# A change to a kernel

A Trainium2 kernel in Tile. Each change is traced through the code before it is run; then its result is given, and at the end why.

## The kernel

This version passes the check below. Lines that stand in the diff are not repeated here, as marked.

~~~python
from contextlib import ExitStack
import concourse.bass as bass
import concourse.tile as tile
from concourse import mybir
from concourse.bass import ts
from concourse.masks import make_identity
from concourse._compat import with_exitstack
F32 = mybir.dt.float32
BF16 = mybir.dt.bfloat16
I32 = mybir.dt.int32
U32 = mybir.dt.uint32
AF = mybir.ActivationFunctionType
ALU = mybir.AluOpType
AX = mybir.AxisListType
PSUM = bass.MemoryType.PSUM
P = 128
L = 256
TB = 512
NSEQ = TB // L
NTT = TB // P
NGR = 2
SL = 256
BIG = 3.0e38
RSQRT = float(0x5F3759DF)
@with_exitstack
def tile_layers(
    ctx: ExitStack,
    tc: tile.TileContext,
    xT: bass.AP,
    wvT: bass.AP,
    bv: bass.AP,
    woT: bass.AP,
    bo: bass.AP,
    w_x: bass.AP,
    w_dt: bass.AP,
    b_dt: bass.AP,
    a_log: bass.AP,
    d_skip: bass.AP,
    w_so: bass.AP,
    b_so: bass.AP,
    gate_w: bass.AP,
    w1: bass.AP,
    w2: bass.AP,
    outT: bass.AP,
):
    nc = tc.nc
    NTOK = xT.shape[1]
    NE, _, FF = w1.shape
    NFC = FF // P
    R = w_dt.shape[0]
    NS = a_log.shape[1]
    GT = NTOK // NGR
    GB = GT // TB
# ... lines 54 to 87 stand in the diff
    bdt_s = load("bdt_s", [P, 1], b_dt, nc.scalar)
    na_s = load("na_s", [P, NS], a_log, nc.scalar)
    dsk_s = load("dsk_s", [P, 1], d_skip, nc.scalar)
    wso_s = load("wso_s", [P, P], w_so, nc.scalar)
# ... lines 92 to 106 stand in the diff
        channel_multiplier=-1,
    )
    rank = const.tile([P, GN, NE], F32, tag="rank", name="rank")
    for e in range(NE):
        nc.gpsimd.memset(rank[:, :, e : e + 1], float(NE - e))
    tcarry = filled("tcarry", [P, NE, GN], 1.0)
    nc.gpsimd.memset(tcarry[:, :, 0:1], 0.0)
    tileno = const.tile([1, NJ, NE], F32, tag="tileno", name="tileno")
    nc.gpsimd.iota(
# ... lines 116 to 153 stand in the diff
    nc.vector.tensor_copy(bow, bo_s.to_broadcast([P, P]))
    matmul(pb[:, 0:P], bvw, wo_s, True, False)
    matmul(pb[:, 0:P], bow, ident, False, True)
# ... lines 157 to 175 stand in the diff
        )
        for _ in range(3):
# ... lines 178 to 241 stand in the diff
        ohs, tops = [], []
        for i in range(2):
            top, at, oh = small(f"top{i}", 1), small(f"at{i}", 1), small(f"oh{i}")
            nc.vector.tensor_reduce(top, lg, AX.X, ALU.max)
            nc.vector.tensor_tensor(oh, lg, wide(top), ALU.is_equal)
            nc.vector.tensor_tensor(oh, oh, rank, ALU.mult)
            nc.vector.tensor_reduce(at, oh, AX.X, ALU.max)
            nc.vector.tensor_tensor(oh, rank, wide(at), ALU.is_equal)
            if i == 0:
                rest = small("rest")
                nc.vector.scalar_tensor_tensor(rest, oh, -BIG, lg, ALU.mult, ALU.add)
                lg = rest
            ohs.append(oh)
# ... lines 255 to 265 stand in the diff
            cum.rearrange("p e t -> p (e t)"), tcarry.rearrange("p e t -> p (e t)"),
            tot.rearrange("p e t -> p (e t)"), 0.0, ALU.mult, ALU.add,
        )
        ni = by_expert("ni", 1, I32)
        nc.vector.tensor_scalar(ni, cum[:, :, GN - 1 : GN], float(SL - 1), None, ALU.add)
        nc.vector.tensor_scalar(ni, ni, 8, None, ALU.arith_shift_right)
        nt, ends = by_expert("nt", 1), by_expert("ends", 1)
        nc.vector.tensor_copy(nt, ni)
        nc.vector.tensor_tensor_scan(
# ... lines 275 to 329 stand in the diff
            e = nc.sync.value_load(s["eji"][0:1, j : j + 1], min_val=0, max_val=NE - 1)
            w1t = fp.tile([P, FF], F32, tag="w1t", name=f"w1t{n}")
            nc.sync.dma_start(out=w1t, in_=w1[bass.ds(e, 1)].rearrange("o d f -> d (o f)"))
            w2t = fp.tile([P, NFC, P], F32, tag="w2t", name=f"w2t{n}")
# ... lines 334 to 542 stand in the diff
    from concourse.bass_utils import run_bass_kernel_spmd
    a = {k.removeprefix("L0_"): np.asarray(v) for k, v in inputs.items()}
    x = a["attn_a_x"]
    b, l, d = x.shape
    heads = 16
    wv = a["attn_a_w_in"].reshape(heads, 3, d // heads, d)[:, 2].reshape(d, d)
    bv = a["attn_a_b_in"].reshape(heads, 3, d // heads)[:, 2].reshape(d, 1)
    laid = {
        "xT": x.reshape(b * l, d).T,
        "wvT": wv.T,
        "bv": bv,
        "woT": a["attn_a_w_out"].T,
        "bo": a["attn_a_b_out"].reshape(d, 1),
        "w_x": a["attn_b_W_x"],
        "w_dt": a["attn_b_W_dt"],
        "b_dt": a["attn_b_b_dt"].reshape(d, 1),
        "a_log": a["attn_b_A_log"],
        "d_skip": a["attn_b_D"].reshape(d, 1),
        "w_so": a["attn_b_W_out"],
        "b_so": a["attn_b_b_out"].reshape(d, 1),
        "gate_w": a["ffn_gate_w"],
        "w1": a["ffn_w1"],
        "w2": a["ffn_w2"],
    }
    nc = bacc.Bacc("TRN2", target_bir_lowering=False, num_devices=1)
    arrays, args = {}, []
    for name, v in laid.items():
        v = np.ascontiguousarray(v)
        arrays[f"in_{name}"] = v
        args.append(
            nc.dram_tensor(f"in_{name}", v.shape, mybir.dt.from_np(v.dtype), kind="ExternalInput").ap()
        )
    args.append(nc.dram_tensor("out_T", (d, b * l), F32, kind="ExternalOutput").ap())
    with tile.TileContext(nc) as tc:
        tile_layers(tc, *args)
    r = run_bass_kernel_spmd(nc, [arrays], core_ids=[0])
    return np.ascontiguousarray(r.results[0]["out_T"].T).reshape(b, l, d)
~~~

## The check

Each version is built for the chip and then run in the instruction-level simulator with its race detector on. The run must end, and the outputs must be finite and agree with the reference within bounds. A version can fail by a data race, a semaphore race, a deadlock, NaN or inf, wrong values, a read of memory that it has not written, or a refusal by the build. The simulator fills memory that was never written with NaN and refuses most reads of bytes that still belong to an earlier tile. Tile gives a tile its slot at its first write; tiles of one tag take their slots in the order in which the code first writes them, while other ready work may be reordered; a deadlock over slots is found when the kernel is built.

## Change 1, to the kernel above

~~~diff
--- before.py
+++ after.py
@@ -54,34 +54,32 @@
     GN = GT // P
     NJ = (2 * GT + NE * (SL - 1)) // SL
     SC = SL // P
+    W = P + 1
+    NSL = NJ * SL
     const = ctx.enter_context(tc.tile_pool(name="const", bufs=1))
     res = ctx.enter_context(tc.tile_pool(name="res", bufs=2))
     wk = ctx.enter_context(tc.tile_pool(name="wk", bufs=2))
-    sm = ctx.enter_context(tc.tile_pool(name="sm", bufs=1))
+    sm = ctx.enter_context(tc.tile_pool(name="sm", bufs=2))
     fp = ctx.enter_context(tc.tile_pool(name="fp", bufs=3))
     sp = ctx.enter_context(tc.tile_pool(name="sp", bufs=2))
-    ps_h = ctx.enter_context(tc.tile_pool(name="ps_h", bufs=2, space=PSUM))
-    ps_y = ctx.enter_context(tc.tile_pool(name="ps_y", bufs=1, space=PSUM))
-    ps_t = ctx.enter_context(tc.tile_pool(name="ps_t", bufs=2, space=PSUM))
-    ps_b = ctx.enter_context(tc.tile_pool(name="ps_b", bufs=2, space=PSUM))
-    ps_s = ctx.enter_context(tc.tile_pool(name="ps_s", bufs=1, space=PSUM))
+    ps = ctx.enter_context(tc.tile_pool(name="ps", bufs=1, space=PSUM))
     def matmul(out, lhsT, rhs, start=True, stop=True):
         nc.tensor.matmul(out=out, lhsT=lhsT, rhs=rhs, start=start, stop=stop)
-    def bank(pool, tag, name, shape=(P, TB)):
-        return pool.tile(list(shape), F32, tag=tag, name=name)
+    def bank(tag, name, shape=(P, TB)):
+        return ps.tile(list(shape), F32, tag=tag, name=name)
     def load(name, shape, src, engine):
         t = const.tile(shape, F32, tag=name, name=name)
         engine.dma_start(out=t, in_=src)
         return t
+    def load_x(b):
+        t = wk.tile([P, TB], F32, tag="xT", name=f"xT_{b}", bufs=4)
+        nc.sync.dma_start(out=t, in_=xT[:, ts(b, TB)])
+        return t
     wv_s = load("wv_s", [P, P], wvT, nc.scalar)
     wo_s = load("wo_s", [P, P], woT, nc.scalar)
+    xT_s = {b: load_x(b) for b in range(4)}
     bv_s = load("bv_s", [P, 1], bv, nc.scalar)
     bo_s = load("bo_s", [P, 1], bo, nc.scalar)
-    xT_s = []
-    for b in range(NTOK // TB):
-        t = wk.tile([P, TB], F32, tag="xT", name=f"xT_{b}", bufs=3)
-        nc.sync.dma_start(out=t, in_=xT[:, ts(b, TB)])
-        xT_s.append(t)
     gw_s = load("gw_s", [P, NE], gate_w, nc.scalar)
     wx_s = load("wx_s", [P, R + 2 * NS], w_x, nc.scalar)
     wdt_s = load("wdt_s", [R, P], w_dt, nc.scalar)
@@ -92,15 +90,17 @@
     bso_s = load("bso_s", [P, 1], b_so, nc.scalar)
     ident = const.tile([P, P], F32, tag="ident", name="ident")
     make_identity(nc, ident)
-    def filled(name, shape, value, dtype=F32, engine=None):
+    def filled(name, shape, value, dtype=F32):
         t = const.tile(shape, dtype, tag=name, name=name)
-        (engine or nc.gpsimd).memset(t, value)
+        nc.gpsimd.memset(t, value)
         return t
-    one_c = filled("one_c", [P, 1], 1.0)
-    lneps = filled("lneps", [P, 1], 13.815510557964274)
-    ones_l = filled("ones_l", [P, L], 1.0)
+    ones_d = filled("ones_d", [P, P], 1.0 / P)
+    blank = filled("blank", [P, SC, W], 0.0)
+    nc.gpsimd.iota(
+        blank[:, :, P : P + 1].bitcast(U32), pattern=[[0, SC], [0, 1]], base=2 * GT,
+        channel_multiplier=0,
+    )
     onesb = filled("onesb", [P, P], 1.0, BF16)
-    ones_d = filled("ones_d", [P, P], 1.0 / P)
     before = const.tile([P, P], BF16, tag="before", name="before")
     nc.gpsimd.affine_select(
         out=before, in_=onesb, pattern=[[1, P]], compare_op=ALU.is_gt, fill=0.0, base=0,
@@ -116,38 +116,42 @@
         tileno, pattern=[[1, NJ], [0, NE]], base=0, channel_multiplier=0,
         allow_small_or_imprecise_dtypes=True,
     )
-    sel = const.tile([96, 2 * NS, P], BF16, tag="sel", name="sel")
-    for q in range(3):
-        nc.vector.tensor_copy(
-            sel[32 * q : 32 * q + 32],
-            ident[:32, :32].unsqueeze(2).to_broadcast([32, 2 * NS, P]),
+    goal = const.tile([P, 2, GN], U32, tag="goal", name="goal")
+    nc.gpsimd.iota(goal, pattern=[[1, 2], [2 * P, GN]], base=0, channel_multiplier=2)
+    one_c = filled("one_c", [P, 1], 1.0)
+    lneps = filled("lneps", [P, 1], 13.815510557964274)
+    ones_l = filled("ones_l", [P, L], 1.0)
+    decay = []
+    for i in range(2):
+        t = const.tile([P, 2, NSEQ, L], F32, tag=f"decay{i}", name=f"decay{i}")
+        nc.gpsimd.memset(t[:, :, :, 0:1], 0.0)
+        decay.append(t)
+    slots = [
+        [tc.dram_tile([NSL, W], F32, name=f"slots{k}_{g}") for k in range(2)] for g in range(NGR)
+    ]
+    ys = [tc.dram_tile([2 * GT, P], F32, name=f"ys_{g}") for g in range(NGR)]
+    def clear(g, k):
+        nc.sync.dma_start(
+            out=slots[g][k - 1].rearrange("(j p c) w -> p j (c w)", p=P, c=SC),
+            in_=blank.rearrange("p c w -> p (c w)").unsqueeze(1).to_broadcast([P, NJ, SC * W]),
         )
-    ZW = NJ * SC * P // 16
-    zero = filled("zero", [P, ZW], 0.0)
-    slots, yslots = [], []
-    for g in range(NGR):
-        s = tc.dram_tile([NJ * SL, P], F32, name=f"slots_{g}")
-        view = s.rearrange("(p r) d -> p (r d)", p=P)
-        for k in range(16):
-            nc.gpsimd.dma_start(out=view[:, ts(k, ZW)], in_=zero)
-        slots.append(s)
-        yslots.append(tc.dram_tile([NJ * SL, P], F32, name=f"yslots_{g}"))
-    pt = bank(ps_t, "t", "wvt_p")
+    clear(0, 1)
+    pt = bank("t", "wvt_p")
     nc.tensor.transpose(pt[:, 0:P], wv_s, ident)
     wv_t = wk.tile([P, P], F32, tag="wtmp", name="wv_t")
     nc.vector.tensor_copy(wv_t, pt[:, 0:P])
-    pw = bank(ps_t, "t", "watt_p")
+    pw = bank("h", "watt_p")
     matmul(pw[:, 0:P], wv_t, wo_s)
     wvo = wk.tile([P, P], F32, tag="wtmp", name="wvo")
     nc.vector.tensor_copy(wvo, pw[:, 0:P])
     centre = wk.tile([P, P], F32, tag="wtmp", name="centre")
-    nc.vector.tensor_tensor(centre, ident, ones_d, ALU.subtract)
-    pw = bank(ps_t, "t", "wcen_p")
+    nc.gpsimd.tensor_tensor(centre, ident, ones_d, ALU.subtract)
+    pw = bank("t", "wcen_p")
     matmul(pw[:, 0:P], centre, wvo)
     iw = const.tile([P, 2, P], F32, tag="iw", name="iw")
-    nc.vector.tensor_copy(iw[:, 0, :], ident)
+    nc.gpsimd.tensor_copy(iw[:, 0, :], ident)
     nc.vector.tensor_copy(iw[:, 1, :], pw[:, 0:P])
-    pb = bank(ps_t, "t", "batt_p")
+    pb = bank("h", "batt_p")
     bvw = wk.tile([P, P], F32, tag="wtmp", name="bvw")
     nc.vector.tensor_copy(bvw, bv_s.to_broadcast([P, P]))
     bow = wk.tile([P, P], F32, tag="wtmp", name="bow")
@@ -157,19 +161,20 @@
     batt = const.tile([P, P], F32, tag="batt", name="batt")
     nc.vector.tensor_copy(batt, pb[:, 0:P])
     st = [dict() for _ in range(NGR)]
-    def rows(g, tag, bufs=None):
-        return res.tile([P, GN, P], F32, tag=tag, name=f"{tag}_{g}", bufs=bufs)
+    for g in range(NGR):
+        st[g]["x"] = res.tile([P, GN, P], F32, tag="x", name=f"x_{g}")
+        st[g]["stats"] = res.tile([P, GN, 6], F32, tag="stats", name=f"stats_{g}")
+    def rows(tag, name):
+        return res.tile([P, GN, P], F32, tag=tag, name=name, bufs=3)
     def rstd_of(stats, n, name):
-        def small(tag, dtype=F32):
-            return sm.tile([P, n], dtype, tag=f"{tag}{n}", name=f"{tag}_{name}", bufs=2)
-        mean, d, m2, v = small("mean"), small("dif"), small("m2"), small("var")
-        nc.vector.tensor_tensor(mean, stats[:, :, 1], stats[:, :, 4], ALU.add)
-        nc.vector.tensor_scalar(mean, mean, 0.5, None, ALU.mult)
+        def small(tag):
+            return sm.tile([P, n], F32, tag=f"{tag}{n}", name=f"{tag}_{name}")
+        mean, d, v = small("mean"), small("dif"), small("var")
         nc.vector.tensor_tensor(d, stats[:, :, 1], stats[:, :, 4], ALU.subtract)
-        nc.vector.tensor_tensor(m2, stats[:, :, 2], stats[:, :, 5], ALU.add)
+        nc.vector.tensor_tensor(v, stats[:, :, 2], stats[:, :, 5], ALU.add)
         nc.vector.scalar_tensor_tensor(d, d, 0.25, d, ALU.mult, ALU.mult)
-        nc.vector.tensor_scalar(m2, m2, 1.0 / P, 1e-5, ALU.mult, ALU.add)
-        nc.vector.tensor_tensor(v, m2, d, ALU.add)
+        nc.vector.tensor_scalar(v, v, 1.0 / P, 1e-5, ALU.mult, ALU.add)
+        nc.vector.tensor_tensor(v, v, d, ALU.add)
         r, t = small("rstd"), small("rt")
         nc.vector.tensor_scalar(
             r.bitcast(I32), v.bitcast(I32), -0.5, RSQRT, ALU.mult, ALU.add
@@ -178,64 +183,80 @@
             nc.vector.tensor_tensor(t, r, r, ALU.mult)
             nc.vector.scalar_tensor_tensor(t, t, -0.5, v, ALU.mult, ALU.mult)
             nc.vector.scalar_tensor_tensor(r, t, 1.5, r, ALU.add, ALU.mult)
-        return mean, r
-    def normalize(out, x, stats, lo, n, name):
+        nc.vector.tensor_tensor(mean, stats[:, :, 1], stats[:, :, 4], ALU.add)
+        nc.vector.scalar_tensor_tensor(mean, mean, -0.5, r, ALU.mult, ALU.mult)
+        return r, mean
+    def statistics(g, lo, n):
         for t in range(lo, lo + n):
-            nc.vector.bn_stats(out=stats[:, t, :], in_=x[:, t, :])
-        mean, r = rstd_of(stats[:, lo : lo + n, :], n, name)
+            nc.vector.bn_stats(out=st[g]["stats"][:, t, :], in_=st[g]["x"][:, t, :])
+    def normalize(out, g, lo, n, r, m):
         for t in range(n):
-            nc.vector.tensor_scalar(
-                out[:, lo + t, :], x[:, lo + t, :], mean[:, t : t + 1], r[:, t : t + 1],
-                ALU.subtract, ALU.mult,
+            nc.scalar.activation(
+                out[:, t, :], st[g]["x"][:, lo + t, :], AF.Identity,
+                bias=m[:, t : t + 1], scale=r[:, t : t + 1],
             )
-    def transposed(x, lo, name):
-        pt = bank(ps_t, "t", name)
+    def transposed(x, lo, tag, name):
+        pt = bank(tag, name)
         for t in range(NTT):
             nc.tensor.transpose(pt[:, ts(t, P)], x[:, lo + t, :], ident)
         return pt
-    def attention(g, b):
+    def attention(g, half):
         s = st[g]
-        if b == 0:
-            s["x"], s["xn"] = rows(g, "x"), rows(g, "xn")
-            s["stats"] = res.tile([P, GN, 6], F32, tag="stats", name=f"stats_{g}")
-        xt = xT_s[g * GB + b]
+        n = 2 * NTT
+        lo = half * n
         pas = []
-        for k in range(NTT // 2):
-            pa = bank(ps_h, "h", f"pa_{g}_{b}_{k}", [P, 2, 2, P])
-            for i in range(2):
-                matmul(pa[:, i], xt[:, ts(2 * k + i, P)], iw)
+        for i in range(2):
+            b = g * GB + 2 * half + i
+            if b + 4 < NTOK // TB and b not in xT_s:
+                xT_s[b] = load_x(b)
+            xt = xT_s.pop(b)
+            pa = bank("BC"[i], f"pa_{b}", [P, NTT, 2, P])
+            for t in range(NTT):
+                matmul(pa[:, t], xt[:, ts(t, P)], iw)
             pas.append(pa)
-        sts = sm.tile([P, NTT, 6], F32, tag="sts", name=f"sts_{g}_{b}", bufs=2)
-        for t in range(NTT):
-            nc.vector.bn_stats(out=sts[:, t, :], in_=pas[t // 2][:, t % 2, 0, :])
-        _, r = rstd_of(sts, NTT, f"a{g}_{b}")
-        lo = b * NTT
-        for t in range(NTT):
-            x = s["x"][:, lo + t, :]
+            if b + 4 < NTOK // TB:
+                xT_s[b + 4] = load_x(b + 4)
+        yield
+        sts = sm.tile([P, n, 6], F32, tag="sts", name=f"sts_{g}_{half}")
+        for t in range(n):
+            nc.vector.bn_stats(out=sts[:, t, :], in_=pas[t // NTT][:, t % NTT, 0, :])
+        r, _ = rstd_of(sts, n, f"a{g}_{half}")
+        for t in range(n):
             nc.vector.scalar_tensor_tensor(
-                x, pas[t // 2][:, t % 2, 1, :], r[:, t : t + 1], batt, ALU.mult, ALU.add
+                s["x"][:, lo + t, :], pas[t // NTT][:, t % NTT, 1, :], r[:, t : t + 1], batt,
+                ALU.mult, ALU.add,
             )
-        for k in range(NTT // 2):
-            x = s["x"][:, lo + 2 * k : lo + 2 * k + 2, :]
-            nc.vector.tensor_tensor(x, x, pas[k][:, :, 0, :], ALU.add)
-        gate(g, b, 1)
-    def gate(g, b, k):
+        for i in range(2):
+            x = s["x"][:, lo + i * NTT : lo + (i + 1) * NTT, :]
+            nc.vector.tensor_tensor(x, x, pas[i][:, :, 0, :], ALU.add)
+        yield
+        yield from gate(g, half, 1)
+    def gate(g, half, k):
         s = st[g]
-        if b == 0:
+        n = 2 * NTT
+        lo = half * n
+        if half == 0:
             s["lg"] = res.tile([P, GN, NE], F32, tag="lg", name=f"lg{k}_{g}")
-        lo = b * NTT
-        normalize(s["xn"], s["x"], s["stats"], lo, NTT, f"f{k}_{g}_{b}")
-        pt = transposed(s["xn"], lo, f"xnT{k}_{g}_{b}")
-        xnT = wk.tile([P, TB], F32, tag="xnT", name=f"xnTs{k}_{g}_{b}")
-        nc.scalar.copy(xnT, pt)
-        lp = bank(ps_b, "bc", f"lp{k}_{g}_{b}", [P, NTT, NE])
-        for t in range(NTT):
-            matmul(lp[:, t, :], xnT[:, ts(t, P)], gw_s)
-        nc.scalar.copy(s["lg"][:, lo : lo + NTT, :], lp)
+            s["xn"] = rows("u", f"xn{k}_{g}")
+        statistics(g, lo, n)
+        r, m = rstd_of(s["stats"][:, lo : lo + n, :], n, f"f{k}_{g}_{half}")
+        for i in range(2):
+            at = lo + i * NTT
+            normalize(s["xn"][:, at : at + NTT, :], g, at, NTT, r[:, ts(i, NTT)], m[:, ts(i, NTT)])
+            yield
+            pt = transposed(s["xn"], at, "t", f"xnT{k}_{g}_{half}_{i}")
+            xnT = wk.tile([P, TB], F32, tag="xnT", name=f"xnTs{k}_{g}_{half}_{i}")
+            nc.scalar.copy(xnT, pt)
+            yield
+            lp = bank("t", f"lp{k}_{g}_{half}_{i}", [P, NTT, NE])
+            for t in range(NTT):
+                matmul(lp[:, t, :], xnT[:, ts(t, P)], gw_s)
+            nc.vector.tensor_copy(s["lg"][:, at : at + NTT, :], lp)
+            yield
     def route(g, k):
         s = st[g]
         def small(tag, width=NE, dtype=F32):
-            return sm.tile([P, GN, width], dtype, tag=tag, name=f"{tag}{k}_{g}", bufs=2)
+            return sm.tile([P, GN, width], dtype, tag=tag, name=f"{tag}{k}_{g}")
         def wide(t):
             return t.to_broadcast([P, GN, NE])
         lg = s["lg"]
@@ -255,11 +276,15 @@
             tops.append(top)
         both = small("both", dtype=BF16)
         nc.vector.tensor_tensor(both, ohs[0], ohs[1], ALU.add)
-        pc = bank(ps_b, "bc", f"pc{k}_{g}", [P, 2, GN, NE])
+        pc = bank("s", f"pc{k}_{g}", [P, 2, GN, NE])
         matmul(pc[:, 0], before, both)
         matmul(pc[:, 1], onesb, both)
+        yield
+        p1, p2 = small("p1", 1), small("p2", 1)
+        nc.vector.tensor_tensor(p2, tops[1], tops[0], ALU.subtract)
+        nc.scalar.activation(p2, p2, AF.Exp)
         def by_expert(tag, width=GN, dtype=F32):
-            return sm.tile([P, NE, width], dtype, tag=tag, name=f"{tag}{k}_{g}", bufs=2)
+            return sm.tile([P, NE, width], dtype, tag=tag, name=f"{tag}{k}_{g}")
         tot, cum = by_expert("tot"), by_expert("cum")
         nc.vector.tensor_copy(tot, pc[:, 1].rearrange("p t e -> p e t"))
         nc.vector.tensor_tensor_scan(
@@ -275,55 +300,66 @@
             ends.rearrange("p e o -> p (e o)"), ones_l[:, :NE],
             nt.rearrange("p e o -> p (e o)"), 0.0, ALU.mult, ALU.add,
         )
-        over = sm.tile([1, NJ, NE], F32, tag="over", name=f"over{k}_{g}", bufs=2)
-        nc.vector.tensor_tensor(
-            over, ends[0:1].rearrange("p e o -> p o e").to_broadcast([1, NJ, NE]), tileno, ALU.is_le
-        )
-        ej = sm.tile([1, NJ], F32, tag="ej", name=f"ej{k}_{g}", bufs=2)
-        nc.vector.tensor_reduce(ej, over, AX.X, ALU.add)
-        eji = sm.tile([1, NJ], I32, tag="eji", name=f"eji{k}_{g}", bufs=2)
-        nc.vector.tensor_scalar(eji, ej, float(NE - 1), None, ALU.min)
-        s["eji"] = eji
-        nc.vector.tensor_tensor(ends, ends, nt, ALU.subtract)
+        starts = by_expert("starts", 1)
+        nc.vector.tensor_tensor(starts, ends, nt, ALU.subtract)
         nc.vector.tensor_tensor(cum, cum, tot, ALU.subtract)
         off = by_expert("off")
         nc.vector.scalar_tensor_tensor(
-            off, ends.to_broadcast([P, NE, GN]), float(SL), cum, ALU.mult, ALU.add
+            off, starts.to_broadcast([P, NE, GN]), float(SL), cum, ALU.mult, ALU.add
         )
         slot = small("slot")
         nc.vector.tensor_tensor(slot, pc[:, 0], off.rearrange("p e t -> p t e"), ALU.add)
-        idx = []
+        s["idx"] = []
         for i in range(2):
             m, f, u = small("m"), small("sf", 1), small(f"idx{i}", 1, U32)
             nc.vector.tensor_tensor(m, ohs[i], slot, ALU.mult)
             nc.vector.tensor_reduce(f, m, AX.X, ALU.add)
             nc.vector.tensor_copy(u, f)
-            idx.append(u)
-        s["idx"] = idx
-        p1, p2 = small("p1", 1), small("p2", 1)
-        nc.vector.tensor_tensor(p2, tops[1], tops[0], ALU.subtract)
-        nc.scalar.activation(p2, p2, AF.Exp)
+            s["idx"].append(u)
         nc.vector.tensor_scalar(p1, p2, 1.0, None, ALU.add)
         nc.vector.reciprocal(p1, p1)
         nc.vector.tensor_tensor(p2, p2, p1, ALU.mult)
         s["p"] = (p1, p2)
-    def dispatch(g, k):
+        yield
+        over = sm.tile([1, NJ, NE], F32, tag="over", name=f"over{k}_{g}")
+        ej = sm.tile([1, NJ], F32, tag="ej", name=f"ej{k}_{g}")
+        s["eji"] = sm.tile([1, NJ], I32, tag="eji", name=f"eji{k}_{g}")
+        def tile_experts():
+            nc.vector.tensor_tensor(
+                over, ends[0:1].rearrange("p e o -> p o e").to_broadcast([1, NJ, NE]), tileno,
+                ALU.is_le,
+            )
+            nc.vector.tensor_reduce(ej, over, AX.X, ALU.add)
+            nc.vector.tensor_scalar(s["eji"], ej, float(NE - 1), None, ALU.min)
+        key = f"in{k}_{g}"
+        for b in range(GB):
+            lo = b * NTT
+            for i in range(2):
+                r = wk.tile([P, NTT, W], F32, tag="row", name=f"row{k}_{g}_{b}_{i}", bufs=4)
+                nc.vector.tensor_tensor(
+                    r[:, :, 0:P], s["xn"][:, lo : lo + NTT, :],
+                    s["p"][i][:, lo : lo + NTT, :].to_broadcast([P, NTT, P]), ALU.mult,
+                )
+                nc.vector.tensor_copy(
+                    r[:, :, P : P + 1].bitcast(U32), goal[:, i, lo : lo + NTT].unsqueeze(2)
+                )
+                for t in range(NTT):
+                    inst = nc.gpsimd.indirect_dma_start(
+                        out=slots[g][k - 1],
+                        out_offset=bass.IndirectOffsetOnAxis(ap=s["idx"][i][:, lo + t, :], axis=0),
+                        in_=r[:, t, :],
+                        in_offset=None,
+                    )
+                    tc.declare_no_dep(inst.ins, group=key, reason="a slot has one token")
+                    tc.add_to_no_dep_group(key, inst.ins)
+                    if t % 2:
+                        yield
+            if b == 0:
+                tile_experts()
+    def experts(g, k, alone):
         s = st[g]
-        key = f"scatter{k}_{g}"
-        for t in range(GN):
-            for i in range(2):
-                inst = nc.gpsimd.indirect_dma_start(
-                    out=slots[g],
-                    out_offset=bass.IndirectOffsetOnAxis(ap=s["idx"][i][:, t, :], axis=0),
-                    in_=s["xn"][:, t, :],
-                    in_offset=None,
-                )
-                tc.declare_no_dep(inst.ins, group=key, reason="a slot has one token")
-                tc.add_to_no_dep_group(key, inst.ins)
-    def experts(g, k):
-        s = st[g]
-        xin = slots[g].rearrange("(j p c) d -> j p c d", p=P, c=SC)
-        yout = yslots[g].rearrange("(j p c) d -> j p c d", p=P, c=SC)
+        xin = slots[g][k - 1].rearrange("(j p c) w -> j p c w", p=P, c=SC)
+        key = f"out{k}_{g}"
         live = {}
         def fetch(j):
             n = f"{k}_{g}_{j}"
@@ -334,209 +370,329 @@
             nc.sync.dma_start(
                 out=w2t, in_=w2[bass.ds(e, 1)].rearrange("o (c p) d -> p (o c) d", p=P)
             )
-            xs = fp.tile([P, SC, P], F32, tag="xs", name=f"xs{n}")
+            xs = fp.tile([P, SC, W], F32, tag="xs", name=f"xs{n}", bufs=5)
             nc.sync.dma_start(out=xs, in_=xin[j])
             live[j] = dict(w1=w1t, w2=w2t, xs=xs)
         def enter(j):
             v, n = live[j], f"{k}_{g}_{j}"
-            pt = bank(ps_t, "t", f"xsT{n}", [P, SL])
+            pt = bank("t", f"xsT{n}", [P, SL])
             for c in range(SC):
-                nc.tensor.transpose(pt[:, ts(c, P)], v["xs"][:, c, :], ident)
-            v["xsT"] = fp.tile([P, SL], F32, tag="xsT", name=f"xsTs{n}")
-            nc.vector.tensor_copy(v["xsT"], pt)
-        def up(j):
+                nc.tensor.transpose(pt[:, ts(c, P)], v["xs"][:, c, 0:P], ident)
+            v["xsT"] = fp.tile([P, SL], F32, tag="xsT", name=f"xsTs{n}", bufs=2)
+            if alone:
+                nc.vector.tensor_copy(v["xsT"], pt)
+            else:
+                nc.scalar.copy(v["xsT"], pt)
+        def up(j, half):
             v, n = live[j], f"{k}_{g}_{j}"
-            v["h"] = []
-            for half in range(NFC // 2):
-                ph = bank(ps_h, "h", f"ph{n}_{half}", [P, 2, SL])
-                for i in range(2):
-                    matmul(ph[:, i], v["w1"][:, ts(2 * half + i, P)], v["xsT"])
-                h = fp.tile([P, 2, SL], F32, tag="h", name=f"h{n}_{half}", bufs=4)
+            if half == 0:
+                v["h"] = fp.tile([P, NFC, SL], F32, tag="h", name=f"h{n}", bufs=2)
+            if not alone:
+                ph = bank("h", f"ph{n}_{half}", [P, 2, SL])
+            elif half == 0:
+                v["ph"] = bank("BC"[j % 2], f"ph{n}", [P, NFC, SL])
+                ph = v["ph"][:, 0:2]
+            else:
+                ph = v["ph"][:, 2:4]
+            for i in range(2):
+                matmul(ph[:, i], v["w1"][:, ts(2 * half + i, P)], v["xsT"])
+            h = v["h"][:, 2 * half : 2 * half + 2]
+            if alone and half:
+                nc.vector.tensor_scalar(h, ph, 0.0, None, ALU.max)
+            else:
                 nc.scalar.activation(h, ph, AF.Relu)
-                v["h"].append(h)
-        def down(j):
+        def down(j, half):
             v, n = live[j], f"{k}_{g}_{j}"
-            py = bank(ps_y, "y", f"py{n}", [P, SL])
-            for c in range(NFC):
-                matmul(py, v["w2"][:, c, :], v["h"][c // 2][:, c % 2], c == 0, c == NFC - 1)
-            v["yT"] = fp.tile([P, SL], F32, tag="yT", name=f"yT{n}")
-            nc.scalar.copy(v["yT"], py)
+            if half == 0:
+                v["py"] = bank("y", f"py{n}", [P, SL])
+            for c in (2 * half, 2 * half + 1):
+                matmul(v["py"], v["w2"][:, c, :], v["h"][:, c], c == 0, c == NFC - 1)
+            if half:
+                v["yT"] = fp.tile([P, SL], F32, tag="yT", name=f"yT{n}", bufs=2)
+                nc.scalar.copy(v["yT"], v["py"])
         def leave(j):
             v, n = live.pop(j), f"{k}_{g}_{j}"
-            pt = bank(ps_t, "t", f"yr{n}", [P, SC, P])
+            pt = bank("t" if not alone else "h", f"yr{n}", [P, SC, P])
             for c in range(SC):
                 nc.tensor.transpose(pt[:, c], v["yT"][:, ts(c, P)], ident)
             yr = fp.tile([P, SC, P], F32, tag="yr", name=f"yrs{n}")
-            nc.vector.tensor_copy(yr, pt)
-            nc.sync.dma_start(out=yout[j], in_=yr)
+            if alone:
+                nc.vector.tensor_copy(yr, pt)
+            else:
+                nc.scalar.copy(yr, pt)
+            for c in range(SC):
+                inst = nc.gpsimd.indirect_dma_start(
+                    out=ys[g],
+                    out_offset=bass.IndirectOffsetOnAxis(
+                        ap=v["xs"][:, c, P : P + 1].bitcast(U32), axis=0
+                    ),
+                    in_=yr[:, c, :],
+                    in_offset=None,
+                    bounds_check=2 * GT - 1,
+                    oob_is_err=False,
+                )
+                tc.declare_no_dep(inst.ins, group=key, reason="a row has one slot")
+                tc.add_to_no_dep_group(key, inst.ins)
         fetch(0)
         fetch(1)
         enter(0)
-        for j in range(NJ + 1):
+        up(0, 0)
+        yield
+        up(0, 1)
+        yield
+        for j in range(NJ):
             if j + 2 < NJ:
                 fetch(j + 2)
             if j + 1 < NJ:
                 enter(j + 1)
-            if j < NJ:
-                up(j)
+            yield
             if j >= 1:
                 leave(j - 1)
-            if j < NJ:
-                down(j)
-    def combine(g, k, b):
-        s = st[g]
-        for t in range(b * NTT, b * NTT + NTT):
-            x = s["x"][:, t, :]
-            for i in range(2):
-                y = wk.tile([P, P], F32, tag="yg", name=f"yg{k}_{g}_{t}_{i}", bufs=8)
-                nc.gpsimd.indirect_dma_start(
-                    out=y,
-                    out_offset=None,
-                    in_=yslots[g],
-                    in_offset=bass.IndirectOffsetOnAxis(ap=s["idx"][i][:, t, :], axis=0),
-                )
-                nc.vector.scalar_tensor_tensor(
-                    x, y, s["p"][i][:, t, :], x, ALU.mult, ALU.add
-                )
+            yield
+            if j + 1 < NJ:
+                up(j + 1, 0)
+            yield
+            down(j, 0)
+            yield
+            if j + 1 < NJ:
+                up(j + 1, 1)
+            yield
+            down(j, 1)
+            yield
+        leave(NJ - 1)
+        yield
+    def collect(g, k, b):
+        y = wk.tile([P, NTT, 2, P], F32, tag="yy", name=f"yy{k}_{g}_{b}")
+        nc.sync.dma_start(
+            out=y.rearrange("p t i d -> p t (i d)"),
+            in_=ys[g].rearrange("(t p i) d -> p t (i d)", p=P, i=2)[
+                :, b * NTT : (b + 1) * NTT
+            ],
+        )
+        x = st[g]["x"][:, b * NTT : (b + 1) * NTT, :]
+        nc.vector.tensor_tensor(x, x, y[:, :, 0, :], ALU.add)
+        nc.vector.tensor_tensor(x, x, y[:, :, 1, :], ALU.add)
+    sel = const.tile([96, 2 * NS, P], BF16, tag="sel", name="sel")
+    def mixer_weights():
+        for q in range(3):
+            nc.gpsimd.tensor_copy(
+                sel[32 * q : 32 * q + 32],
+                ident[:32, :32].unsqueeze(2).to_broadcast([32, 2 * NS, P]),
+            )
+        nc.scalar.activation(na_s, na_s, AF.Exp)
+        nc.vector.tensor_scalar(ha_s, na_s, -0.5, None, ALU.mult)
+        nc.vector.tensor_scalar(na_s, na_s, -1.0, None, ALU.mult)
+        pt = bank("t", "wxr_p")
+        nc.tensor.transpose(pt[0:R, 0:P], wx_s[:, 0:R], ident)
+        wxr = wk.tile([R, P], F32, tag="wtmp", name="wxr")
+        nc.vector.tensor_copy(wxr, pt[0:R, 0:P])
+        pw = bank("t", "wd_p")
+        matmul(pw[:, 0:P], wxr, wdt_s)
+        nc.vector.tensor_copy(wd_s, pw[:, 0:P])
+        nc.vector.tensor_scalar(wsd_s, wso_s, dsk_s, None, ALU.mult)
+        nc.vector.tensor_scalar(wso_s, wso_s, 0.5, None, ALU.mult)
     ha_s = const.tile([P, NS], F32, tag="ha_s", name="ha_s")
-    nc.scalar.activation(na_s, na_s, AF.Exp)
-    nc.vector.tensor_scalar(ha_s, na_s, -0.5, None, ALU.mult)
-    nc.vector.tensor_scalar(na_s, na_s, -1.0, None, ALU.mult)
-    pt = bank(ps_t, "t", "wxr_p")
-    nc.tensor.transpose(pt[0:R, 0:P], wx_s[:, 0:R], ident)
-    wxr = wk.tile([R, P], F32, tag="wtmp", name="wxr")
-    nc.vector.tensor_copy(wxr, pt[0:R, 0:P])
-    pw = bank(ps_t, "t", "wd_p")
-    matmul(pw[:, 0:P], wxr, wdt_s)
     wd_s = const.tile([P, P], F32, tag="wd_s", name="wd_s")
-    nc.vector.tensor_copy(wd_s, pw[:, 0:P])
     wsd_s = const.tile([P, P], F32, tag="wsd_s", name="wsd_s")
-    nc.vector.tensor_scalar(wsd_s, wso_s, dsk_s, None, ALU.mult)
-    nc.vector.tensor_scalar(wso_s, wso_s, 0.5, None, ALU.mult)
-    decay = []
-    for i in range(3):
-        t = const.tile([P, NSEQ, L], F32, tag=f"decay{i}", name=f"decay{i}")
-        nc.gpsimd.memset(t[:, :, 0:1], 0.0)
-        decay.append(t)
     def before_ssm(g):
         s = st[g]
-        def wide(tag, bufs=1):
-            return sp.tile([P, GB, TB], F32, tag=tag, name=f"{tag}_{g}", bufs=bufs)
-        s["u"], s["delta"], s["pieces"] = wide("u", 2), wide("delta", 2), []
-        z = wide("z")
-        lt = s["xn"].rearrange("p (b t) d -> p b (t d)", b=GB)
         for b in range(GB):
-            lo = b * NTT
-            normalize(s["xn"], s["x"], s["stats"], lo, NTT, f"s_{g}_{b}")
-            pt = transposed(s["xn"], lo, f"uT_{g}_{b}")
-            u = s["u"][:, b, :]
-            nc.scalar.copy(u, pt)
-            dp = bank(ps_t, "t", f"dp_{g}_{b}")
-            matmul(dp, wd_s, u)
-            nc.scalar.activation(s["delta"][:, b, :], dp, AF.Relu, bias=bdt_s)
-            nc.scalar.activation(z[:, b, :], dp, AF.Abs, bias=bdt_s)
-            bc = bank(ps_b, "bc", f"bcr_{g}_{b}", [2 * NS, TB])
-            matmul(bc, wx_s[:, R : R + 2 * NS], u)
-            pcs = sp.tile([96, TB], BF16, tag="pieces", name=f"pieces_{g}_{b}", bufs=GB + 2)
-            r1 = sp.tile([2 * NS, TB], F32, tag="r1", name=f"r1_{g}_{b}", bufs=1)
-            p2 = sp.tile([2 * NS, TB], BF16, tag="p2", name=f"p2_{g}_{b}", bufs=1)
-            nc.scalar.copy(pcs[0:32], bc)
-            nc.vector.tensor_tensor(r1, bc, pcs[0:32], ALU.subtract)
-            nc.scalar.copy(p2, r1)
-            nc.vector.tensor_tensor(pcs[64:96], r1, p2, ALU.subtract)
-            nc.scalar.copy(pcs[32:64], p2)
-            s["pieces"].append(pcs)
-        nc.scalar.activation(z, z, AF.Exp, scale=-1.0)
-        nc.scalar.activation(lt, z, AF.Ln, bias=one_c)
-        d = s["delta"]
-        nc.gpsimd.tensor_tensor(d, d, lt, ALU.add)
-        nc.vector.tensor_scalar(lt, z, 1.0, -1.0, ALU.add, ALU.add)
-        nc.gpsimd.tensor_tensor(z, z, lt, ALU.subtract)
-        nc.gpsimd.tensor_tensor(d, d, z, ALU.add)
-    def ssm(g, b):
+            collect(g, 1, b)
+            statistics(g, b * NTT, NTT)
+            yield
+        r, m = rstd_of(s["stats"], GN, f"s_{g}")
+        u_all = rows("u", f"u_{g}")
+        s["u"] = u_all.rearrange("p (b t) d -> p b (t d)", b=GB)
+        s["delta"] = sp.tile([P, GB, TB], F32, tag="delta", name=f"delta_{g}")
+        s["pieces"] = []
+        yield
+        for b2 in range(GB // 2):
+            z = sp.tile([P, 2, TB], F32, tag="z", name=f"z_{g}_{b2}", bufs=1)
+            lt = sp.tile([P, 2, TB], F32, tag="lt", name=f"lt_{g}_{b2}", bufs=1)
+            for i in range(2):
+                b = 2 * b2 + i
+                lo = b * NTT
+                xn = wk.tile([P, NTT, P], F32, tag="xnT", name=f"xns_{g}_{b}")
+                normalize(xn, g, lo, NTT, r[:, lo : lo + NTT], m[:, lo : lo + NTT])
+                yield
+                pt = transposed(xn, 0, "t", f"uT_{g}_{b}")
+                u = s["u"][:, b, :]
+                nc.scalar.copy(u, pt)
+                yield
+                dp = bank("t", f"dp_{g}_{b}")
+                matmul(dp, wd_s, u)
+                nc.scalar.activation(s["delta"][:, b, :], dp, AF.Relu, bias=bdt_s)
+                nc.scalar.activation(z[:, i, :], dp, AF.Abs, bias=bdt_s)
+                yield
+                bc = bank("t", f"bcr_{g}_{b}", [2 * NS, TB])
+                matmul(bc, wx_s[:, R : R + 2 * NS], u)
+                pcs = sp.tile([96, TB], BF16, tag="pieces", name=f"pieces_{g}_{b}", bufs=GB + 2)
+                r1 = sp.tile([2 * NS, TB], F32, tag="r1", name=f"r1_{g}_{b}", bufs=1)
+                p2 = sp.tile([2 * NS, TB], BF16, tag="p2", name=f"p2_{g}_{b}", bufs=1)
+                nc.scalar.copy(pcs[0:32], bc)
+                nc.vector.tensor_tensor(r1, bc, pcs[0:32], ALU.subtract)
+                nc.scalar.copy(p2, r1)
+                nc.vector.tensor_tensor(pcs[64:96], r1, p2, ALU.subtract)
+                nc.scalar.copy(pcs[32:64], p2)
+                s["pieces"].append(pcs)
+                yield
+            nc.scalar.activation(z, z, AF.Exp, scale=-1.0)
+            nc.scalar.activation(lt, z, AF.Ln, bias=one_c)
+            d = s["delta"][:, 2 * b2 : 2 * b2 + 2, :]
+            nc.gpsimd.tensor_tensor(d, d, lt, ALU.add)
+            nc.vector.tensor_scalar(lt, z, 1.0, -1.0, ALU.add, ALU.add)
+            nc.gpsimd.tensor_tensor(z, z, lt, ALU.subtract)
+            nc.gpsimd.tensor_tensor(d, d, z, ALU.add)
+            yield
+    def ssm(g):
         s = st[g]
-        u, delta, pcs = s["u"][:, b, :], s["delta"][:, b, :], s["pieces"][b]
-        later = sp.tile([P, NSEQ, L + 1], F32, tag="later", name=f"later_{g}_{b}")
-        nc.gpsimd.memset(later[:, :, L : L + 1], 0.0)
-        for q in range(NSEQ):
+        pairs = [(b, n) for b in range(GB) for n in range(0, NS, 2)]
+        blocks, live = {}, {}
+        def begin(b):
+            delta, u = s["delta"][:, b, :], s["u"][:, b, :]
+            later = sp.tile([P, NSEQ, L + 1], F32, tag="later", name=f"later_{g}_{b}")
+            nc.gpsimd.memset(later[:, :, L : L + 1], 0.0)
+            for q in range(NSEQ):
+                nc.vector.tensor_tensor_scan(
+                    later[:, q, 0:L][:, ::-1], ones_l, delta[:, ts(q, L)][:, ::-1], 0.0,
+                    ALU.mult, ALU.add,
+                )
+            du = sp.tile([P, TB], F32, tag="du", name=f"du_{g}_{b}")
+            nc.gpsimd.tensor_tensor(du, delta, u, ALU.mult)
+            blocks[b] = dict(later=later, du=du, delta=delta.rearrange("p (s l) -> p s l", l=L))
+        def curves(i):
+            b, n = pairs[i]
+            v = blocks[b]
+            a = decay[i % 2]
+            th = sp.tile([P, 2, TB], F32, tag="th", name=f"th_{g}_{b}_{n}", bufs=3)
+            for k in range(2):
+                nc.scalar.activation(
+                    a[:, k, :, 1:L], v["delta"][:, :, 1:L], AF.Exp, scale=na_s[:, n + k : n + k + 1]
+                )
+                nc.scalar.activation(
+                    th[:, k, :].rearrange("p (s l) -> p s l", l=L), v["later"][:, :, 1 : L + 1],
+                    AF.Tanh, bias=lneps, scale=ha_s[:, n + k : n + k + 1],
+                )
+            live[i] = dict(a=a, th=th)
+        def spread(i, tag, off):
+            b, n = pairs[i]
+            p = bank(tag, f"{tag}_{g}_{b}_{n}", [P, 2, TB])
+            for k in range(2):
+                matmul(p[:, k, :], sel[:, off + n + k, :], s["pieces"][b])
+            live[i][tag] = p
+        def weigh(i):
+            b, n = pairs[i]
+            v = live[i]
+            v["w"] = sp.tile([P, 2, TB], F32, tag="w", name=f"w_{g}_{b}_{n}")
+            du = blocks[b]["du"].unsqueeze(1).to_broadcast([P, 2, TB])
+            nc.vector.tensor_tensor(v["w"], du, v["B"], ALU.mult)
+        def scan(i):
+            v = live[i]
+            w = v["w"].rearrange("p k t -> p (k t)")
             nc.vector.tensor_tensor_scan(
-                later[:, q, 0:L][:, ::-1], ones_l, delta[:, ts(q, L)][:, ::-1], 0.0,
-                ALU.mult, ALU.add,
+                w, v["a"].rearrange("p k s l -> p (k s l)"), w, 0.0, ALU.mult, ALU.add
             )
-        du = sp.tile([P, TB], F32, tag="du", name=f"du_{g}_{b}")
-        nc.gpsimd.tensor_tensor(du, delta, u, ALU.mult)
-        so = bank(ps_s, "so", f"so_{g}_{b}")
-        matmul(so, wsd_s, u, True, False)
-        dv = delta.rearrange("p (s l) -> p s l", l=L)
-        def tmp(tag, bufs=3):
-            return sp.tile([P, TB], F32, tag=tag, name=f"{tag}_{g}_{b}_{n}", bufs=bufs)
-        for n in range(NS):
-            a = decay[n % 3]
+        def read(i):
+            v = live[i]
+            nc.vector.scalar_tensor_tensor(v["th"], v["th"], 1.0, v["C"], ALU.add, ALU.mult)
+            nc.gpsimd.tensor_tensor(v["th"], v["th"], v["w"], ALU.mult)
+        def add(i):
+            b, n = pairs[i]
+            v = live.pop(i)
+            if n == 0:
+                blocks[b]["so"] = bank("s", f"so_{g}_{b}")
+                matmul(blocks[b]["so"], wsd_s, s["u"][:, b, :], True, False)
+            for k in range(2):
+                matmul(blocks[b]["so"], wso_s, v["th"][:, k, :], False, n + k == NS - 1)
+        def end(b):
+            so = blocks.pop(b)["so"]
+            sos = sp.tile([P, NTT, P], F32, tag="sos", name=f"sos_{g}_{b}")
             nc.scalar.activation(
-                a[:, :, 1:L], dv[:, :, 1:L], AF.Exp, scale=na_s[:, n : n + 1]
+                sos.rearrange("p t d -> p (t d)"), so, AF.Identity, bias=bso_s
             )
-            th = tmp("th")
-            nc.scalar.activation(
-                th.rearrange("p (s l) -> p s l", l=L), later[:, :, 1 : L + 1], AF.Tanh,
-                bias=lneps, scale=ha_s[:, n : n + 1],
-            )
-            bp = bank(ps_b, "bc", f"bp_{g}_{b}_{n}")
-            matmul(bp, sel[:, n, :], pcs)
-            w = tmp("w")
-            nc.vector.tensor_tensor(w, du, bp, ALU.mult)
-            h = tmp("hs")
-            nc.vector.tensor_tensor_scan(
-                h, a.rearrange("p s l -> p (s l)"), w, 0.0, ALU.mult, ALU.add
-            )
-            cp = bank(ps_b, "bc", f"cp_{g}_{b}_{n}")
-            matmul(cp, sel[:, NS + n, :], pcs)
-            nc.vector.scalar_tensor_tensor(th, th, 1.0, cp, ALU.add, ALU.mult)
-            q = tmp("q")
-            nc.gpsimd.tensor_tensor(q, h, th, ALU.mult)
-            matmul(so, wso_s, q, False, n == NS - 1)
-        sos = sp.tile([P, NTT, P], F32, tag="sos", name=f"sos_{g}_{b}")
-        nc.scalar.activation(
-            sos.rearrange("p t d -> p (t d)"), so, AF.Identity, bias=bso_s
+            yield
+            pt = transposed(sos, 0, "t", f"soT_{g}_{b}")
+            x = s["x"][:, b * NTT : b * NTT + NTT, :]
+            nc.vector.tensor_tensor(x, x, pt.rearrange("p (t d) -> p t d", d=P), ALU.add)
+            yield
+            if b % 2:
+                yield from gate(g, b // 2, 2)
+        tails = []
+        N = len(pairs)
+        begin(0)
+        curves(0)
+        spread(0, "B", 0)
+        spread(0, "C", NS)
+        weigh(0)
+        for i in range(N):
+            b, n = pairs[i]
+            if n == NS - 4 and b + 1 < GB:
+                begin(b + 1)
+            if i + 1 < N:
+                curves(i + 1)
+                spread(i + 1, "B", 0)
+            yield
+            scan(i)
+            if tails:
+                next(tails[0], None)
+            if i >= 1:
+                add(i - 1)
+                if pairs[i - 1][1] == NS - 2:
+                    tails = [end(pairs[i - 1][0])]
+            yield
+            read(i)
+            if i + 1 < N:
+                spread(i + 1, "C", NS)
+            yield
+            if i + 1 < N:
+                weigh(i + 1)
+            if tails:
+                next(tails[0], None)
+            yield
+        for t in tails:
+            yield from t
+        add(N - 1)
+        yield from end(GB - 1)
+    def finish(g):
+        for b in range(GB):
+            collect(g, 2, b)
+            pt = transposed(st[g]["x"], b * NTT, "th"[b % 2], f"oT_{g}_{b}")
+            o = wk.tile([P, TB], F32, tag="xnT", name=f"oTs_{g}_{b}")
+            nc.scalar.copy(o, pt)
+            nc.sync.dma_start(out=outT[:, ts(g * GB + b, TB)], in_=o)
+            yield
+    def together(main, side=None, rate=1.0):
+        due = 0.0
+        for _ in main:
+            due += rate
+            while side is not None and due >= 1.0:
+                next(side, None)
+                due -= 1.0
+    def chain(*gens):
+        for gen in gens:
+            yield from gen
+    def do(f, *a):
+        f(*a)
+        yield
+    E = mybir.EngineType
+    with tc.manual_schedule(engines={E.PE, E.DVE, E.Activation, E.SP}):
+        together(chain(attention(0, 0), attention(0, 1)))
+        together(route(0, 1), chain(do(clear, 1, 1), attention(1, 0), attention(1, 1)), 1.0)
+        together(
+            experts(0, 1, True),
+            chain(route(1, 1), do(mixer_weights), do(clear, 0, 2), do(clear, 1, 2)), 0.5,
         )
-        pt = transposed(sos, 0, f"soT_{g}_{b}")
-        x = s["x"][:, b * NTT : b * NTT + NTT, :]
-        nc.vector.tensor_tensor(x, x, pt.rearrange("p (t d) -> p t d", d=P), ALU.add)
-    def finish(g, b):
-        pt = transposed(st[g]["x"], b * NTT, f"oT_{g}_{b}")
-        o = wk.tile([P, TB], F32, tag="oT", name=f"oTs_{g}_{b}")
-        nc.scalar.copy(o, pt)
-        nc.sync.dma_start(out=outT[:, ts(g * GB + b, TB)], in_=o)
-    for g in range(NGR):
-        for b in range(GB):
-            attention(g, b)
-        route(g, 1)
-        dispatch(g, 1)
-    experts(0, 1)
-    for b in range(GB):
-        combine(0, 1, b)
-    before_ssm(0)
-    for b in range(GB):
-        ssm(0, b)
-        gate(0, b, 2)
-    route(0, 2)
-    dispatch(0, 2)
-    experts(1, 1)
-    for b in range(GB):
-        combine(1, 1, b)
-    before_ssm(1)
-    for b in range(GB):
-        ssm(1, b)
-        gate(1, b, 2)
-    experts(0, 2)
-    for b in range(GB):
-        combine(0, 2, b)
-        finish(0, b)
-    route(1, 2)
-    dispatch(1, 2)
-    experts(1, 2)
-    for b in range(GB):
-        combine(1, 2, b)
-        finish(1, b)
+        e1 = experts(1, 1, False)
+        together(before_ssm(0), e1, 1.0)
+        together(ssm(0), e1, 1.0)
+        together(e1)
+        together(before_ssm(1), route(0, 2), 1.0)
+        e2 = experts(0, 2, False)
+        together(ssm(1), e2, 1.1)
+        together(e2)
+        together(route(1, 2), finish(0), 0.3)
+        together(experts(1, 2, True))
+        together(finish(1))
 def kernel(**inputs):
     import numpy as np
     import concourse.bacc as bacc
~~~

### Trace

1. Hunks in order.
 - Pools: `sm` goes to 2 bufs. One PSUM pool `ps` (bufs=1) has tags t, h, B, C, y, s. `xT` has 4 bufs.
 - Constants: `blank`, `goal`, two `decay` tiles of [P,2,NSEQ,L]. `centre`, `iw` and `sel` partly move to GpSimd.
 - DRAM: `slots[g][k]` with W=129 columns, `ys[g]`, `clear`.
 - `rstd_of`/`normalize`: return r and -mean*r; ScalarE applies them.
 - `attention`, `gate`, `route`, `experts`, `before_ssm`, `ssm`, `finish` become generators. Rows are weighted before the experts, and outputs scatter by the index in column 128.
 - Driver: `together` interleaves under `manual_schedule` for PE, DVE, Activation and SP.

2. Sizes. `attention` runs two halves of two blocks, so GB=4, GT=2048, GN=16, NTOK=4096. `ph[:, 2:4]` means NFC=4. `sel` with 96 = 3*32 rows gives NS=16. NE is not printed; with NE=8, NJ=(4096+2040)//256=23.

3. PSUM. t, h, y and s are at most 512 fp32, one bank each. B and C are 1024 fp32 (`[P, NTT, 2, P]`, `[P, NFC, SL]`, `[P, 2, TB]`), two banks each. 4+4=8 banks, all of PSUM. Each matmul stays in one bank: `pa[:, t]` is 256 columns at offset 256t, and `p[:, k, :]` is a full bank. `pc` is 2*16*8=256 columns. DVE reading both banks of B in `weigh` is legal; the Trainium skill (Advanced Engine Details) says one instruction may read several banks.

4. SBUF bytes per partition, tiles rounded to 32, with R=8.
 - const: 11 tiles of 512 =5632; small ones 256+288; blank 1056; bf16 masks 512; tileno 736; goal 128; ones_l and iw 2048; sel and decay 16384. Total 27040.
 - res: x 16384, stats 768, u 24576, lg 1024 = 42752.
 - wk: 8192+1024+4096+8320+8192=29824.
 - sm: about 13312.
 - fp: 6144+6144+5280+2048+8192+2048+3072=32928.
 - sp: 16384+8192+6144+3072+4160+4096+12288+8192+4096=66624.
 Sum 212480. The SBUF page gives 224-16, about 208 KiB (about 212,800 bytes). It fits by about 350 bytes, on assumed NE and R; this stays a risk.

5. Does any side generator stop unfinished? `together` advances the side only on yields of main. `route`: 2 + 4*2*2 = 18 yields. Side of phase two: clear 1, each attention 2+6=8, so 17. Eighteen calls reach the last yield, after which no work remains. `experts`: 2+23*6+1=141, times 0.5 = 70, against 18+3. `before_ssm`: 4+1+2*9=23 against route's 18. `e1` and `e2` are drained by `together(e1)`, `together(e2)`. `finish(0)`: 18*0.3 gives 5 calls against 4 blocks. Closed.

6. Slot deadlock with bufs=1: is a new PSUM tile written in code before the old one's last read? Tag t: each write and its evacuation share a segment in `enter`, `leave`, `gate`, `end`, `before_ssm`. Tag h likewise. Tags B and C in attention: reads follow one yield, the next half comes later in the same chain, and `route` uses only s. Alone experts use `"BC"[j % 2]`; up(j+1,0) takes the other tag, and ph(j-1) was fully read in trip j-2. Its sides use s and t only.

7. `ssm` trips. Before trip 0: B0 and C0 written, weigh(0) reads B0. Trip 0: spread(1,B), scan(0), read(0) reads C0, spread(1,C), weigh(1). Trip i repeats this. At trip 8 (b=1,n=0), add(7) closes so_0 and sets the tail; the call at the trip's end emits the Identity that reads `so`. Trip 9 then runs add(8), which opens so_1 in bank s. Read precedes write. Last: add(31), then end(3). A tail gets about 16 calls per block and needs at most 8, plus one to finish.

8. Rotation. th, 3 bufs: curves(i+1) replaces th(i-2), whose add ran in trip i-1. w, 2 bufs: weigh(i+1) replaces w(i-1), read in trip i-1. `decay[i % 2]`: scan(i-1) precedes curves(i+1). Column 0 stays 0 for each k and sequence, so the 1024-long scan restarts four times. later and du of b+1 replace those of b-1. Closed.

9. Tag u, 3 bufs, in first-write order: xn1_0, xn1_1, u_0, xn2_0, u_1, xn2_1. xn2_0 follows route(0,1); u_1 follows route(1,1); xn2_1 follows ssm(0). Expert tiles: fetch(j+2) at trip j needs the w slots of j-1, already used by down(j-1,1). xs spans j-1 to j+2 before leave(j-1): four of five. h, xsT and yT hold two. wtmp: centre replaces wv_t after watt_p. xT: load b+4 follows the matmuls of b; `xT_s.pop` prevents a double load.

10. Indices. goal = i+256t+2p, which is the row of `(t p i)` in `collect`. Slot order `(j p c)` is the same in `clear`, the load and the index column. Unfilled slots carry 4096, above `bounds_check=2 * GT - 1`, so they are skipped; each of 4096 rows is written once. `clear` covers all NJ*256 slots and precedes every scatter in code: (0,1) at the start, (1,1) first in its side, k=2 after mixer_weights. Unread bytes? None found. The U32 copy on DVE is exact below 2^24.

11. Values. `rstd_of` gives v=(M2a+M2b)/P+1e-5+((a-b)/2)^2, and mean becomes -0.5*(a+b)*r; Identity yields (x-mean)*r. Weighting before ReLU is valid because p>0 and the experts have no bias. `wsd_s` is formed before `wso_s` is halved. `mixer_weights` runs in phase three, before `before_ssm`.

12. Ordering around the no-dep groups: keys `in{k}_{g}` and `out{k}_{g}` exempt only scatters into distinct rows; the printed code leaves `clear`, the xs loads and `collect` outside. A collect waits on all of its group's scatters if Tile keeps those edges, as the group use implies.

13. GpSimd operands. No PSUM operand reaches it: `centre`, `iw`, `sel`, `th*w` are all SBUF. The `sel` copy reads partitions 0-31 and writes 32q onward; the Trainium skill does not say that GpSimd refuses differing start partitions. Not closed by a rule, a small risk. In-place scan uses the same pattern for input and output, so each element is read before its write.

14. Weighing: no certain fault found. The riskiest access is `collect` reading `ys[g]` in full, closed by `goal` naming every row once and by `together(e1)`/`together(e2)` draining experts first. Remaining doubts, in order: the margin of about 350 bytes on assumed constants, then the GpSimd `sel` copy. The forecast is a pass.

Verdict before the run: it passes the check (chance of passing: 80 in 100).

### Result

The version passed the check.

## Why change 1 passed

A near version deadlocked:

~~~text
DeadlockException: Deadlock detected!
Tile later_0_2_3210 (needed by I-3211, InstMemset from kernel.py::552) is waiting for a slot of tag 'later' of pool 'sp' (bufs=2); all of that tag's slots are held by later_0_0_2493, later_0_1_2808.
Tile w2t1_0_3_1017 (needed by I-1018, InstDMACopy from kernel.py::370) is waiting for a slot of tag 'w2t' of pool 'fp' (bufs=3); all of that tag's slots are held by w2t1_0_0_861, w2t1_0_1_876, w2t1_0_2_927.
Tile xsT1_0_1_931 (needed by I-932, InstMatmult from kernel.py::380) is waiting for a slot of tag 't' of pool 'ps' (bufs=1); all of that tag's slots are held by pc1_1_913.
[cut]
~~~

From that version to this one:

~~~diff
--- before.py
+++ after.py
@@ -98,6 +98,6 @@
     blank = filled("blank", [P, SC, W], 0.0)
     nc.gpsimd.iota(
-        blank[:, :, P : P + 1].bitcast(U32), pattern=[[1, SC], [0, 1]], base=2 * GT,
-        channel_multiplier=SC,
+        blank[:, :, P : P + 1].bitcast(U32), pattern=[[0, SC], [0, 1]], base=2 * GT,
+        channel_multiplier=0,
     )
     onesb = filled("onesb", [P, P], 1.0, BF16)
@@ -130,5 +130,5 @@
         [tc.dram_tile([NSL, W], F32, name=f"slots{k}_{g}") for k in range(2)] for g in range(NGR)
     ]
-    ys = [tc.dram_tile([2 * GT + SL, P], F32, name=f"ys_{g}") for g in range(NGR)]
+    ys = [tc.dram_tile([2 * GT, P], F32, name=f"ys_{g}") for g in range(NGR)]
     def clear(g, k):
         nc.sync.dma_start(
@@ -277,5 +277,5 @@
         both = small("both", dtype=BF16)
         nc.vector.tensor_tensor(both, ohs[0], ohs[1], ALU.add)
-        pc = bank("t", f"pc{k}_{g}", [P, 2, GN, NE])
+        pc = bank("s", f"pc{k}_{g}", [P, 2, GN, NE])
         matmul(pc[:, 0], before, both)
         matmul(pc[:, 1], onesb, both)
@@ -429,6 +429,8 @@
                     in_=yr[:, c, :],
                     in_offset=None,
+                    bounds_check=2 * GT - 1,
+                    oob_is_err=False,
                 )
-                tc.declare_no_dep(inst.ins, group=key, reason="a row has one slot, or no reader")
+                tc.declare_no_dep(inst.ins, group=key, reason="a row has one slot")
                 tc.add_to_no_dep_group(key, inst.ins)
         fetch(0)
@@ -464,5 +466,5 @@
         nc.sync.dma_start(
             out=y.rearrange("p t i d -> p t (i d)"),
-            in_=ys[g][0 : 2 * GT].rearrange("(t p i) d -> p t (i d)", p=P, i=2)[
+            in_=ys[g].rearrange("(t p i) d -> p t (i d)", p=P, i=2)[
                 :, b * NTT : (b + 1) * NTT
             ],
~~~

The tightest place is `pc` in `route`: its matmuls run before a `yield`, and its readers, the `tot` copy and the `slot` add, come after it. PSUM tags have one slot each and `manual_schedule` fixes the order of PE and DVE, so a tile held across a `yield` must not share a tag with a tile that the partner generator writes there and evacuates on the engine that reads the held tile.

Here the line is `pc = bank("s", f"pc{k}_{g}", [P, 2, GN, NE])`. The near version used "t". Its message names the pair: `xsT1_0_1_931` waits for a slot of 't' held by `pc1_1_913`. That is `enter(1)` of `experts(0, 1, True)` running beside `route(1, 1)`.

The remaining leg of the cycle is likely this, as the message is cut. PE and DVE are in `manual_schedule`. The alone `enter` does `nc.vector.tensor_copy(v["xsT"], pt)`, emitted before the `tot` copy. DVE therefore waits for the transposes, they wait for `pc`'s slot, and that waits for a later DVE read. The `later` and `w2t` entries likely queue behind it.

In "s" the only other tile is `so`, opened inside `ssm`. No `route` runs beside an `ssm`, and each `so` has been read by the end of its `ssm`. The rule, that a slot is freed after all accesses to its tile, here last its reads, comes from the Tile page, where a tile's release depends on all accessors.

The trace in hindsight. The forecast was right. Step 6 decided it: "Its sides use s and t only", with every write and read of t inside one segment. It did not follow `pc` across its `yield`, nor test that `pc` and `so` never meet in s. Step 14 instead ranked `collect` as riskiest.

One loose wording, in step 5: "Eighteen calls reach the last yield". That side has 17 yields, so seventeen calls reach the last and the eighteenth ends it; the conclusion stands. One false reason, in step 9: `xT_s.pop` only removes the key; what guards against a second load is the test `b not in xT_s`, and each block is already loaded when it is reached. The byte totals of step 4 recount to 212480, about 350 under the usable space of about 212,800.

The pass settles for the build and simulator the space margin and the `sel` copy, both resting on guesses (NE, R, no printed rule), and step 12's "if Tile keeps those edges". It settles nothing about the chip.

To carry over. When generators are interleaved under a manual schedule with single-slot PSUM tags, list each tile whose write and last read lie on opposite sides of a `yield`, and check that no generator running beside it writes that tag.
